# Projection splitting kept on the ScalarE, Q/K/V stores and group loads reordered, and the feed-forward hidden layer and GELU cut into five pieces

A Trainium2 kernel in raw Bass, reviewed for correctness before it was run.

## The reference

~~~python
import numpy as np
import jax
import jax.numpy as jnp
def _softmax(x, axis=-1):
    return jax.nn.softmax(x, axis=axis)
def _gelu(x):
    return jax.nn.gelu(x, approximate=True)
def _silu(x):
    return jax.nn.silu(x)
def _sigmoid(x):
    return jax.nn.sigmoid(x)
def _layernorm(x, axis=-1, eps=1e-05):
    m = jnp.mean(x, axis=axis, keepdims=True)
    v = jnp.var(x, axis=axis, keepdims=True)
    return (x - m) / jnp.sqrt(v + eps)
def _scatter_add(tgt, idx, src, axis=0):
    return tgt.at[idx].add(src)
def _segment_sum(src, seg, n):
    return jax.ops.segment_sum(src, seg, n)
kernel_name = 'mk_sandwich_d1_jaxref_r8_39612c'
def setup_inputs(seed: int=0):
    np.random.seed(seed)
    _w = jnp.asarray
    def _L0_attn_setup():
        import jax, jax.numpy as jnp
        import numpy as np
        from math import sqrt
        EMBED = 128
        HEADS = 16
        key = jax.random.key(seed)
        k1, k2, k3, k4, k5 = jax.random.split(key, 5)
        x = jax.random.normal(k1, (2, 256, EMBED), dtype=jnp.float32)
        s = 1.0 / sqrt(EMBED)
        W_qkv = jax.random.normal(k2, (EMBED, 3 * EMBED), dtype=jnp.float32) * s
        b_qkv = jax.random.normal(k3, (3 * EMBED,), dtype=jnp.float32) * 0.01
        W_out = jax.random.normal(k4, (EMBED, EMBED), dtype=jnp.float32) * s
        b_out = jax.random.normal(k5, (EMBED,), dtype=jnp.float32) * 0.01
        return {'x': x, 'W_qkv': W_qkv, 'b_qkv': b_qkv, 'W_out': W_out, 'b_out': b_out}
    _L0_attn_in = _L0_attn_setup()
    def _L0_ffn_setup():
        import jax, jax.numpy as jnp
        import numpy as np
        D_MODEL = 128
        EXPANSION = 4
        D_HIDDEN = D_MODEL * EXPANSION
        NUM_STAGES = int(np.log2(D_HIDDEN))
        def butterfly(y, weights, dim):
            lead = y.shape[:-1]
            for stage in range(weights.shape[0]):
                s = 2 ** stage
                nb = dim // (2 * s)
                yr = y.reshape(*lead, nb, 2, s)
                a = yr[..., 0, :]
                b = yr[..., 1, :]
                w = weights[stage].reshape(nb, s, 2, 2)
                na = w[..., 0, 0] * a + w[..., 0, 1] * b
                nb2 = w[..., 1, 0] * a + w[..., 1, 1] * b
                y = jnp.stack([na, nb2], axis=-2).reshape(*lead, dim)
            return y
        key = jax.random.key(seed)
        ks = jax.random.split(key, 6)
        B, S = (4, 256)
        x = jax.random.normal(ks[0], (B, S, D_MODEL), jnp.float32)
        W_exp = jax.random.normal(ks[1], (D_MODEL, D_HIDDEN), jnp.float32) * 0.02
        b_exp = jnp.zeros((D_HIDDEN,), jnp.float32)
        up_weights = jax.random.normal(ks[2], (NUM_STAGES, D_HIDDEN // 2, 2, 2), jnp.float32) * 0.02
        up_bias = jnp.zeros((D_HIDDEN,), jnp.float32)
        down_weights = jax.random.normal(ks[3], (NUM_STAGES, D_HIDDEN // 2, 2, 2), jnp.float32) * 0.02
        W_con = jax.random.normal(ks[4], (D_HIDDEN, D_MODEL), jnp.float32) * 0.02
        b_con = jnp.zeros((D_MODEL,), jnp.float32)
        down_bias = jnp.zeros((D_MODEL,), jnp.float32)
        return dict(x=x, W_exp=W_exp, b_exp=b_exp, up_weights=up_weights, up_bias=up_bias, down_weights=down_weights, W_con=W_con, b_con=b_con, down_bias=down_bias)
    _L0_ffn_in = _L0_ffn_setup()
    _d = {'L0_attn_x': _L0_attn_in['x'], 'L0_attn_W_qkv': _L0_attn_in['W_qkv'], 'L0_attn_b_qkv': _L0_attn_in['b_qkv'], 'L0_attn_W_out': _L0_attn_in['W_out'], 'L0_attn_b_out': _L0_attn_in['b_out'], 'L0_ffn_W_exp': _L0_ffn_in['W_exp'], 'L0_ffn_b_exp': _L0_ffn_in['b_exp'], 'L0_ffn_up_weights': _L0_ffn_in['up_weights'], 'L0_ffn_up_bias': _L0_ffn_in['up_bias'], 'L0_ffn_down_weights': _L0_ffn_in['down_weights'], 'L0_ffn_W_con': _L0_ffn_in['W_con'], 'L0_ffn_b_con': _L0_ffn_in['b_con'], 'L0_ffn_down_bias': _L0_ffn_in['down_bias']}
    _x0 = _d['L0_attn_x']
    _d['L0_attn_x'] = jax.random.normal(jax.random.fold_in(jax.random.key(seed), 1), (4, 1024, 128), dtype=_x0.dtype)
    del _x0
    return _d
def reference(L0_attn_x, L0_attn_W_qkv, L0_attn_b_qkv, L0_attn_W_out, L0_attn_b_out, L0_ffn_W_exp, L0_ffn_b_exp, L0_ffn_up_weights, L0_ffn_up_bias, L0_ffn_down_weights, L0_ffn_W_con, L0_ffn_b_con, L0_ffn_down_bias):
    def _L0_attn_ref(x, W_qkv, b_qkv, W_out, b_out):
        import jax, jax.numpy as jnp
        import numpy as np
        from math import sqrt
        EMBED = 128
        HEADS = 16
        B, N, E = x.shape
        H = HEADS
        d = E // H
        qkv = x @ W_qkv + b_qkv
        q, k, v = jnp.split(qkv, 3, axis=2)
        q = q.reshape(B, N, H, d)
        k = k.reshape(B, N, H, d)
        v = v.reshape(B, N, H, d)
        energy = jnp.einsum('bqhe,bkhe->bqhk', q, k)
        attn = jax.nn.softmax(energy, axis=-1) / sqrt(E)
        out = jnp.einsum('bihv,bvhd->bihd', attn, v)
        out = out.reshape(B, N, E)
        return out @ W_out + b_out
    def _L0_ffn_ref(x, W_exp, b_exp, up_weights, up_bias, down_weights, W_con, b_con, down_bias):
        import jax, jax.numpy as jnp
        import numpy as np
        D_MODEL = 128
        EXPANSION = 4
        D_HIDDEN = D_MODEL * EXPANSION
        NUM_STAGES = int(np.log2(D_HIDDEN))
        def butterfly(y, weights, dim):
            lead = y.shape[:-1]
            for stage in range(weights.shape[0]):
                s = 2 ** stage
                nb = dim // (2 * s)
                yr = y.reshape(*lead, nb, 2, s)
                a = yr[..., 0, :]
                b = yr[..., 1, :]
                w = weights[stage].reshape(nb, s, 2, 2)
                na = w[..., 0, 0] * a + w[..., 0, 1] * b
                nb2 = w[..., 1, 0] * a + w[..., 1, 1] * b
                y = jnp.stack([na, nb2], axis=-2).reshape(*lead, dim)
            return y
        h = jnp.einsum('bsd,dh->bsh', x, W_exp) + b_exp
        h = butterfly(h, up_weights, D_HIDDEN)
        h = jax.nn.gelu(h + up_bias, approximate=False)
        h = butterfly(h, down_weights, D_HIDDEN)
        y = jnp.einsum('bsh,hd->bsd', h, W_con) + b_con
        return y + down_bias
    x = L0_attn_x
    x = x + _layernorm(_L0_attn_ref(_layernorm(x, axis=-1), L0_attn_W_qkv, L0_attn_b_qkv, L0_attn_W_out, L0_attn_b_out), axis=-1)
    x = x + _layernorm(_L0_ffn_ref(_layernorm(x, axis=-1), L0_ffn_W_exp, L0_ffn_b_exp, L0_ffn_up_weights, L0_ffn_up_bias, L0_ffn_down_weights, L0_ffn_W_con, L0_ffn_b_con, L0_ffn_down_bias), axis=-1)
    return x
_drawn_inputs = setup_inputs
def setup_inputs(seed=0):
    import zlib
    import numpy as np
    out = dict(_drawn_inputs(seed))
    spreads = {'L0_ffn_b_exp': (0.0, 0.1),
     'L0_ffn_up_bias': (0.0, 0.1),
     'L0_ffn_b_con': (0.0, 0.1),
     'L0_ffn_down_bias': (0.0, 0.1)}
    factors = {'L0_attn_b_qkv': 2.925}
    for name, (base, spread) in spreads.items():
        noise = np.random.default_rng([zlib.crc32(name.encode()), seed]).standard_normal(out[name].shape)
        drawn = base * np.exp(spread * noise) if base else spread * noise
        out[name] = jnp.asarray(drawn.astype(out[name].dtype))
    for name, factor in factors.items():
        out[name] = (out[name] * factor).astype(out[name].dtype)
    return out
~~~

## The kernel before

This version passed the check below.

Parts that the change does not touch are left out, as marked.

~~~python
import math
from contextlib import ExitStack
import numpy as np
import concourse.bass as bass
from concourse import mybir
FP32 = mybir.dt.float32
BF16 = mybir.dt.bfloat16
ALU = mybir.AluOpType
ACT = mybir.ActivationFunctionType
AX = mybir.AxisListType
P = 128
B, N, E = 4, 1024, 128
H = 16
D = E // H
HG = 4
NG = H // HG
GROUPS = B * NG
KT = N // P
TILES = B * KT
QH = N // 2
QT = QH // P
UNITS = GROUPS * 2
PARTS = 3
PROD = PARTS * PARTS * D
ROWS = PROD + PARTS
VW = D + 1
HID = 512
HC = HID // P
STAGES = int(math.log2(HID))
EPS = 1e-5
ONES_BF16 = float(np.array([0x3F803F80], np.uint32).view(np.float32)[0])
ROT = (0, 1, 7)
MW = 96
LEAD = 12
STEPS = KT
TB = 512
BT = TB // P
BLOCKS = B * N // TB
def attention_ffn_kernel(nc, x, w_qkv, b_qkv, w_out, b_out, w_exp, b_exp, up_w, up_b, down_w,
                         w_con, b_con, down_b, out):
    q_dram = nc.dram_tensor("q_parts", (GROUPS, PARTS, D * HG, N), BF16, kind="Internal").ap()
    k_dram = nc.dram_tensor("k_parts", (GROUPS, PARTS, D * HG, N), BF16, kind="Internal").ap()
    v_dram = nc.dram_tensor("v_ones", (GROUPS, P, KT * HG * VW), FP32, kind="Internal").ap()
    o_dram = nc.dram_tensor("o_sums", (GROUPS, 2, HG * VW, QH), FP32, kind="Internal").ap()
    ctx = ExitStack()
    with ctx:
        def sb(name, shape, dt=FP32):
            return ctx.enter_context(nc.sbuf_tensor(name, shape, dt))
        def sem(name):
            return ctx.enter_context(nc.semaphore(name))
# ... lines 51 to 58 left out
        wexp = sb("wexp", [P, HID])
        wcon = sb("wcon", [P, HC, E])
        bexp = sb("bexp", [1, HID])
        upb = sb("upb", [1, HID])
# ... lines 63 to 72 left out
        wst = sb("wst", [P, 2, 4 * HID // 2])
        up_y = sb("up_y", [P, 2, HID])
        dn_y = sb("dn_y", [P, 2, HID])
        row_y = sb("row_y", [1, 2, HID])
        bf_t = sb("bf_t", [P, 2, HID])
        wdn = sb("wdn", [P, HC, E])
        bup = sb("bup", [P, HC])
        x_all = sb("x_all", [P, TILES, E])
        stats = sb("stats", [P, KT, 6])
# ... lines 82 to 95 left out
        qkf = sb("qkf", [P, 2, N])
        qkr = sb("qkr", [P, 2, N])
        osb = qkr[:, :, :].rearrange("p w (c t) -> p (w c) t", t=QH)
        qkp = sb("qkp", [P, 2, PARTS, 2, N], BF16)
        vst = sb("vst", [P, 2, NG, KT, HG, VW])
        o_in = sb("o_in", [2 * HG * VW, 2, 2, TB])
        rec = sb("rec", [P, BT * H])
        att = xn[:, 0:BT, :]
        att_t = xt[:, 0, 0:TB]
        yb = xn[:, BT:2 * BT, :]
        y2 = sb("y2", [P, BT, E])
        x1n = sb("x1n", [P, BT, E])
        x1t = sb("x1t", [P, TB])
        st3 = sb("st3", [P, 3, BT, 6])
        mv3 = sb("mv3", [P, 3, BT, 2])
# ... lines 111 to 114 left out
        zeros = sb("zeros", [P, 2, BT])
        gt = qkf[:, :, :].rearrange("p w (c t) -> p (w c) t", t=TB)
        ps = ctx.enter_context(nc.psum_tensor("ps", [P, 8, 512], FP32))
        w_attn_loaded = sem("w_attn_loaded")
# ... lines 119 to 137 left out
        part1_ready = sem("part1_ready")
        res1_ready = sem("res1_ready")
        part2_ready = sem("part2_ready")
        part3_ready = sem("part3_ready")
        parts_stored = [sem(f"parts_stored{s}") for s in range(2)]
# ... lines 143 to 163 left out
        y_mm = sem("y_mm")
        y_read = sem("y_read")
        st_ready = sem("st_ready")
        mv_pair = sem("mv_pair")
        pool_pair = sem("pool_pair")
        rs_pair = sem("rs_pair")
        y_normed = sem("y_normed")
        x1_ready = sem("x1_ready")
        x1n_ready = sem("x1n_ready")
        x1_tr = sem("x1_tr")
        x1t_ready = sem("x1t_ready")
        h_mm = sem("h_mm")
        gelu_done = sem("gelu_done")
        y2_mm = sem("y2_mm")
        y2_read = sem("y2_read")
        st_out = sem("st_out")
        mv_out = sem("mv_out")
        pool_out = sem("pool_out")
        rs_out = sem("rs_out")
        y2_normed = sem("y2_normed")
        res_ready = sem("res_ready")
        vones_ready = sem("vones_ready")
        lnc_ready = sem("lnc_ready")
        res_stored = [sem(f"res_stored{s}") for s in range(2)]
        block = ctx.enter_context(nc.Block())
        N_ATTN_W, N_FFN_W = 3, 6
        STORES = 2 * PARTS + 1
        KQ = 16 * 3 * PARTS
        MROW = 16
        OST = 16 * HG
        CH = 5
        STEP_IT = 4 * STEPS
        TURNS = UNITS * STEPS // STEP_IT
        TURN_FILLS = 4 * (4 * STEPS + 1)
        assert TURN_FILLS % len(ROT) == 0
        BF_STEPS = 3 * 3 * STAGES + 2
        VECTOR_PART2 = 2
        HBANK = (2, 3, 4, 6)
        def fill_of(c, k):
            return 4 * c + k + (max(c - 2, 0) // STEPS)
        def fill_of_m(u, last=False):
            return fill_of(u * STEPS + STEPS - 1, 3) + 1 + (0 if last else 8)
        @block.sync
        def _(sp):
            for b in range(B):
                sp.dma_start(x_all[:, b * KT:(b + 1) * KT, :],
                             x[b].rearrange("(t p) e -> p t e", p=P)).then_inc(x_loaded[b], 16)
                if b == 0:
                    sp.dma_start(wqkv[:, :], w_qkv).then_inc(w_attn_loaded, 16)
                    sp.dma_start(brow[:, :], b_qkv.rearrange("(o n) -> o n", o=1)).then_inc(w_attn_loaded, 16)
                    sp.dma_start(bv[:, :], b_qkv[2 * E:].partition_broadcast(P)).then_inc(w_attn_loaded, 16)
            sp.dma_start(wout[:, :], w_out).then_inc(w_out_loaded, 16)
            sp.dma_start(bout[:, :], b_out.partition_broadcast(P)).then_inc(w_out_loaded, 16)
            def load_group(slot, group):
                for j in range(PARTS):
                    r = j * PARTS * D
                    for half in range(2):
                        sp.dma_start(qx[r:r + PARTS * D, slot, half, :, :],
                                     q_dram[bass.ds(group, 1), :, :, half * QH:(half + 1) * QH]
                                     .rearrange("o i (e h) t -> (o i e) h t", h=HG)).then_inc(kq_loaded[slot], 16)
                    sp.dma_start(kx[r:r + PARTS * D, slot].rearrange("r h t -> r (h t)"),
                                 k_dram[bass.ds(group, 1), j].rearrange("o (e h) t -> o e (h t)", h=HG)
                                 .to_broadcast([PARTS, D, HG * N])).then_inc(kq_loaded[slot], 16)
            def load_v(slot, group):
                sp.dma_start(vg[:, slot].rearrange("p t h c -> p (t h c)"),
                             v_dram[bass.ds(group, 1)].rearrange("o p f -> (o p) f")).then_inc(v_loaded[slot], 16)
            def load_m_rows(turn, du, last=False):
                sp.wait_ge(max_read, turn * TURN_FILLS + fill_of_m(du, last) + 1)
                slot, half = (du // 2) % 2, du % 2
                sp.dma_start(qx[PROD:ROWS, slot, half, :, :].rearrange("i h t -> i (h t)"),
                             mrow[:, :]).then_inc(m_rows_loaded, 16)
            def store_o(turn, du):
                half = du % 2
                sp.wait_ge(o_bank_free, turn * 4 + du + 2)
                for h in range(HG):
# ... lines 239 to 245 left out
            def store_res(bt, half):
                sp.wait_ge(res_ready, bt * 2 + half + 1)
                sp.dma_start(out[bass.ds(bt, 1), half * TB:(half + 1) * TB, :]
                             .rearrange("o (t p) e -> p (o t) e", p=P),
                             x_all[:, bass.ds((bt * 2 + half) * BT, BT), :]
                             ).then_inc(res_stored[half], 16)
            def turn_dmas(turn, last):
                load_m_rows(turn, 1)
                store_o(turn, 0)
                load_m_rows(turn, 2)
                if not last:
                    sp.wait_ge(exp_scores, turn * 2 * STEP_IT + STEP_IT)
                    load_group(0, turn * 2 + 2)
                store_o(turn, 1)
                if not last:
                    sp.wait_ge(pv_done, turn * STEP_IT + STEP_IT // 2)
                    load_v(0, turn * 2 + 2)
                load_m_rows(turn, 3, last)
                if last:
                    for t in (2, 3):
                        sp.wait_ge(o_tr, t - 1)
                        load_o(t // 2, t % 2)
                store_o(turn, 2)
                if not last:
                    load_m_rows(turn, 4)
                    sp.wait_ge(exp_scores, turn * 2 * STEP_IT + 2 * STEP_IT)
                    load_group(1, turn * 2 + 3)
                store_o(turn, 3)
                if not last:
                    sp.wait_ge(pv_done, turn * STEP_IT + STEP_IT)
                    load_v(1, turn * 2 + 3)
            def store_parts(b):
                s = b % 2
                for i, ready in enumerate((part1_ready, part2_ready, part3_ready)):
                    for w, dst in ((0, q_dram), (1, k_dram)):
                        sp.wait_ge(ready, 2 * b + w + 1)
                        sp.dma_start(dst[b * NG:(b + 1) * NG, i, :, :], qkp[:, s, i, w, :]
                                     ).then_inc(parts_stored[s], 16)
                    if i == 0:
                        sp.wait_ge(v_copied, b + 1)
                        sp.dma_start(v_dram[b * NG:(b + 1) * NG, :, :].rearrange("g p f -> p g f"),
                                     vst[:, s].rearrange("p g t h c -> p g (t h c)")).then_inc(parts_stored[s], 16)
            store_parts(0)
            sp.wait_ge(ones_cleared, 2)
            sp.wait_ge(parts_stored[0], 16 * STORES)
            load_group(0, 0)
            store_parts(1)
            load_v(0, 0)
            load_group(1, 1)
            load_v(1, 1)
            store_parts(2)
            store_parts(3)
            for s in range(2):
                sp.wait_ge(parts_stored[s], 16 * STORES * (B // 2))
            load_m_rows(0, 0)
            with sp.Fori(0, TURNS - 1) as turn:
                turn_dmas(turn, False)
            for half in range(2):
                sp.wait_ge(o_stored[half], OST * 3 * NG)
                load_o(0, half)
            turn_dmas(TURNS - 1, True)
            for t in (4, 5):
                sp.wait_ge(o_tr, t - 1)
                load_o(t // 2, t % 2)
            for half in range(2):
                sp.wait_ge(o_stored[half], OST * GROUPS)
            for t in (6, 7):
                sp.wait_ge(o_tr, t - 1)
                load_o(t // 2, t % 2)
                store_res(0, t % 2)
            with sp.Fori(1, B) as bt:
                for half in range(2):
                    store_res(bt, half)
            for half in range(2):
                sp.wait_ge(res_stored[half], 16 * B)
        @block.gpsimd
        def _(pool):
            nc.gpsimd.memset(ident[:, :], 0.0).then_inc(consts_ready, 1)
            nc.gpsimd.memset(ident_bf[:, :], 0.0).then_inc(consts_ready, 1)
            nc.gpsimd.memset(one[:, :], 1.0).then_inc(consts_ready, 1)
            nc.gpsimd.memset(neghalf[:, :], -0.5).then_inc(consts_ready, 1)
            nc.gpsimd.memset(eps_c[:, :], EPS).then_inc(consts_ready, 1)
            nc.gpsimd.memset(mparts[:, PARTS * HG * QT:], 0.0).then_inc(consts_ready, 1)
            pool.wait_ge(consts_ready, 6)
            nc.gpsimd.memset(mv3[:, :, :, :].rearrange("p n t c -> p (n t c)"), 1.0).then_inc(lnc_ready, 1)
            nc.gpsimd.memset(zeros[:, :, :], 0.0).then_inc(lnc_ready, 1)
            for m in (ident, ident_bf):
                nc.gpsimd.affine_select(out=m[:, :], in_=m[:, :], compare_op=ALU.not_equal, fill=1.0,
# ... lines 334 to 353 left out
            for b in range(B):
                for w in range(2):
                    pool.wait_ge(part2_ready, 2 * b + w + 1)
                    if b > 0 or w > 0:
                        pool.wait_ge(part3_ready, 2 * b + w)
                    nc.gpsimd.tensor_tensor(qkp[:, b % 2, 2, w, :], qkr[:, w, :], qkp[:, b % 2, 1, w, :],
                                            ALU.subtract).then_inc(part3_ready, 1)
            steps = [0]
# ... lines 362 to 385 left out
            for n in range(2 * STAGES):
# ... lines 387 to 389 left out
                if n < STAGES:
                    butterfly(wexp[:, :] if k == 0 else up_y[:, (k + 1) % 2, :], up_y[:, k % 2, :], w,
                              2 ** k, P, False)
                    butterfly(bexp[:, :] if k == 0 else row_y[:, (k + 1) % 2, :], row_y[:, k % 2, :], w[0:1, :],
# ... lines 394 to 402 left out
            def scales(norms, n, ready, local, done, used, value):
                rows = len(range(*norms.indices(3)))
                pool.wait_ge(ready, n + 1)
                nc.gpsimd.tensor_tensor(ve3[:, norms, :], mv3[:, norms, :, 1],
# ... lines 407 to 442 left out
        def _(act):
            act.dma_start(wexp[:, :], w_exp).then_inc(w_ffn_loaded, 16)
            act.dma_start(wcon[:, :, :], w_con.rearrange("(c p) e -> p c e", p=P)).then_inc(w_ffn_loaded, 16)
            act.dma_start(bexp[:, :], b_exp.rearrange("(o n) -> o n", o=1)).then_inc(w_ffn_loaded, 16)
            act.dma_start(upb[:, :], up_b.rearrange("(o n) -> o n", o=1)).then_inc(w_ffn_loaded, 16)
            act.dma_start(bcon[:, :], b_con.partition_broadcast(P)).then_inc(w_ffn_loaded, 16)
            act.dma_start(bdown[:, :], down_b.partition_broadcast(P)).then_inc(w_ffn_loaded, 16)
            act.wait_ge(consts_ready, 8)
            nc.scalar.copy(first_use[:, :], one[:, :])
            def copy_xt(b):
                for k in range(2):
                    act.wait_ge(xt_mm, 2 * b + k + 1)
                    nc.scalar.copy(xt[:, b % 2, k * 512:(k + 1) * 512], ps[:, k, :]).then_inc(xt_ready, 1)
            def add_bias(b, w):
                act.wait_ge(qk_mm, 2 * b + w + 1)
                if b > 0:
                    act.wait_ge(res1_ready, 2 * b + w - 1)
                nc.scalar.activation(qkf[:, w, :].rearrange("p (k n) -> p k n", k=2),
                                     ps[:, 2 + 2 * w:4 + 2 * w, :], ACT.Identity,
                                     bias=bqk[:, w:w + 1]).then_inc(qkf_ready, 1)
            def part1(b, w):
                act.wait_ge(qkf_ready, 2 * b + w + 1)
                if b > 1:
                    act.wait_ge(parts_stored[b % 2], 16 * STORES * (b // 2))
                nc.scalar.copy(qkp[:, b % 2, 0, w, :], qkf[:, w, :]).then_inc(part1_ready, 1)
            def part2(b, w):
                act.wait_ge(res1_ready, 2 * b + w + 1)
                nc.scalar.copy(qkp[:, b % 2, 1, w, :], qkr[:, w, :]).then_inc(part2_ready, 1)
            copy_xt(0)
            act.wait_ge(setup_copied, 1)
            for b in range(B):
                add_bias(b, 0)
                part1(b, 0)
                add_bias(b, 1)
                if b + 1 < B:
                    copy_xt(b + 1)
                part1(b, 1)
                if b < VECTOR_PART2:
                    part2(b, 0)
                    part2(b, 1)
            act.wait_ge(setup_mm, 2)
            nc.scalar.copy(dn_y[:, 1, :], ps[:, 0, :]).then_inc(setup_copied, 1)
            def copy_o(turn, du):
                act.wait_ge(pv_done, turn * STEP_IT + STEPS * (du + 1))
                if du == 3:
                    act.wait_ge(o_stored[0], turn * (2 * OST) + 2 * OST)
                    act.wait_ge(o_stored[1], turn * (2 * OST) + OST)
                nc.scalar.copy(osb[:, du, :], ps[:, 6, :]).then_inc(o_bank_free, 1)
            def weights(turn):
                for s in range(STEP_IT):
                    if s % STEPS == 1 and s > 1:
                        copy_o(turn, s // STEPS - 1)
                    for j in range(2):
                        n = 2 * s + j
                        act.wait_ge(exp_scores, turn * 2 * STEP_IT + n + 1)
                        if j == 0 and s > 1:
                            act.wait_ge(pv_done, turn * STEP_IT + s - 1)
                        nc.scalar.activation(pr[:, n % 4, :, :], ps[:, 2 + 2 * j:4 + 2 * j, :],
                                             ACT.Exp).then_inc(exp_done, 1)
                copy_o(turn, 3)
            act.wait_ge(o_bank_free, 1)
            with act.Fori(0, TURNS - 1) as turn:
                weights(turn)
            weights(TURNS - 1)
            act.wait_ge(ffn_w_ready, 2)
            def copy_x1(t):
                act.wait_ge(x1_tr, t + 1)
                nc.scalar.copy(x1t[:, :], ps[:, 7, :]).then_inc(x1t_ready, 1)
            def gelu(t, c):
                act.wait_ge(h_mm, t * HC + c + 1)
                nc.scalar.activation(gt[:, c, :], ps[:, HBANK[c], :], ACT.Gelu,
                                     bias=bup[:, c:c + 1]).then_inc(gelu_done, 1)
            def copy_att(t):
                act.wait_ge(att_tr, t + 1)
                nc.scalar.copy(att_t[:, :], ps[:, 7, :]).then_inc(att_t_ready, 1)
            def norm0(k):
                act.wait_ge(rs_pair, k + 3)
                for tt in range(BT):
                    last = nc.scalar.activation(x1n[:, tt, :], x_all[:, bass.ds((k + 1) * BT + tt, 1), :]
                                                .rearrange("p o e -> p (o e)"), ACT.Identity,
                                                bias=nb3[:, 0, tt:tt + 1], scale=rs3[:, 0, tt:tt + 1])
                last.then_inc(x1n_ready, 1)
            def norm2(t):
                act.wait_ge(rs_out, t + 1)
                for tt in range(BT):
                    last = nc.scalar.activation(y2[:, tt, :], y2[:, tt, :], ACT.Identity,
                                                bias=nb3[:, 2, tt:tt + 1], scale=rs3[:, 2, tt:tt + 1])
                last.then_inc(y2_normed, 1)
            def turn_act(k, front, mid, ffn, back):
                if ffn:
                    for c in range(HC):
                        gelu(k, c)
                if front:
                    copy_att(k + 3)
                if mid:
                    norm0(k)
                    copy_x1(k + 1)
                if back:
                    norm2(k - 1)
            copy_x1(0)
            turn_act(0, True, True, True, False)
            with act.Fori(1, BLOCKS - 3) as k:
                turn_act(k, True, True, True, True)
            for k in range(BLOCKS - 3, BLOCKS):
                turn_act(k, False, k + 1 < BLOCKS, k < BLOCKS, True)
        @block.vector
        def _(dve):
            def batch_stats(b):
                dve.wait_ge(x_loaded[b], 16)
                if b > 0:
                    dve.wait_ge(mv_ready, b)
                for t in range(KT):
                    last = nc.vector.bn_stats(stats[:, t, :], x_all[:, b * KT + t, :])
                last.then_inc(stats_ready, 1)
                dve.wait_ge(stats_ready, b + 1)
                for t in range(KT):
                    last = nc.vector.bn_aggr(mv[:, b % 2, t, :], stats[:, t, :])
                last.then_inc(mv_ready, 1)
            def batch_xn(b):
                dve.wait_ge(rstd_ready, b + 1)
                dve.wait_ge(mv_ready, b + 1)
                if b > 0:
                    dve.wait_ge(xt_mm, 2 * b)
                for t in range(KT):
                    last = nc.vector.tensor_scalar(xn[:, t, :], x_all[:, b * KT + t, :], mv[:, b % 2, t, 0:1],
                                                   rstd[:, b % 2, t:t + 1], ALU.subtract, ALU.mult)
                last.then_inc(xn_ready, 1)
            batch_stats(0)
            dve.wait_ge(w_attn_loaded, 16 * N_ATTN_W)
            for w in range(2):
                nc.vector.tensor_copy(wqk[:, w, :].rearrange("p (g e h) -> p g e h", e=D, h=HG),
                                      wqkv[:, w * E:(w + 1) * E].rearrange("p (g h e) -> p g e h", e=D, h=HG)
                                      ).then_inc(perm_ready, 1)
                nc.vector.tensor_copy(brow_qk[:, w, :].rearrange("p (g e h) -> p g e h", e=D, h=HG),
                                      brow[:, w * E:(w + 1) * E].rearrange("p (g h e) -> p g e h", e=D, h=HG)
                                      ).then_inc(perm_ready, 1)
            batch_xn(0)
            dve.wait_ge(setup_mm, 1)
            nc.vector.tensor_copy(bqk[:, :], ps[:, 7, 0:2]).then_inc(setup_copied, 1)
            batch_stats(1)
            batch_xn(1)
            batch_stats(2)
            def residual(b, w):
                dve.wait_ge(part1_ready, 2 * b + w + 1)
                if b > 0:
                    dve.wait_ge(part2_ready, 2 * b + w - 1)
                    dve.wait_ge(part3_ready, 2 * b + w - 1)
                nc.vector.tensor_tensor(qkr[:, w, :], qkf[:, w, :], qkp[:, b % 2, 0, w, :],
                                        ALU.subtract).then_inc(res1_ready, 1)
                if b >= VECTOR_PART2:
                    dve.wait_ge(res1_ready, 2 * b + w + 1)
                    nc.vector.tensor_copy(qkp[:, b % 2, 1, w, :], qkr[:, w, :]).then_inc(part2_ready, 1)
            dve.wait_ge(vones_ready, 1)
            for b in range(B):
                s = b % 2
                residual(b, 0)
                if b == 0:
                    batch_stats(3)
                residual(b, 1)
                if b + 2 < B:
                    batch_xn(b + 2)
                dve.wait_ge(v_mm, b + 1)
                if b > 1:
                    dve.wait_ge(parts_stored[s], 16 * STORES * (b // 2))
                for t in range(KT):
                    last = nc.vector.tensor_tensor(
                        vst[:, s, :, t, :, 0:D],
                        ps[:, 6 + t // 4, (t % 4) * P:(t % 4 + 1) * P].rearrange("p (g h e) -> p g h e", h=HG, e=D),
                        bv[:, :].rearrange("p (g h e) -> p g h e", h=HG, e=D), ALU.add)
                last.then_inc(v_copied, 1)
            def split_maxima(turn, du, step):
                if step == 0:
                    dve.wait_ge(max_read, turn * TURN_FILLS + fill_of(du * STEPS + STEPS - 1, 3) + 1)
                    ins = nc.vector.tensor_reduce(negm[:, :], mx[:, du % 2, :, :], AX.X, ALU.max, negate=True)
                else:
                    dve.wait_ge(mchain, turn * (4 * CH) + du * CH + step)
                if step == 1:
                    ins = nc.vector.tensor_copy(mparts[:, 0:HG * QT], negm[:, :])
                if step == 2:
                    ins = nc.vector.tensor_tensor(mres[:, :], negm[:, :], mparts[:, 0:HG * QT], ALU.subtract)
                if step == 3:
                    ins = nc.vector.tensor_copy(mparts[:, HG * QT:2 * HG * QT], mres[:, :])
                if step == 4:
                    ins = nc.vector.tensor_tensor(mparts[:, 2 * HG * QT:3 * HG * QT], mres[:, :],
                                                  mparts[:, HG * QT:2 * HG * QT], ALU.subtract)
                ins.then_inc(mchain, 1)
            def copy_m(turn, du, last=False):
                n = fill_of_m(du, last)
# ... lines 631 to 660 left out
            nc.vector.tensor_copy(wdn[:, :, :].rearrange("p c e -> p (c e)"), ps[:, 7, :]).then_inc(ffn_w_ready, 1)
            nc.vector.tensor_copy(bup[:, :], ps[:, 0, 0:HC]).then_inc(ffn_w_ready, 1)
            def divide(t):
                dve.wait_ge(o_tr, t + 1)
# ... lines 665 to 757 left out
            nc.vector.tensor_tensor(x_all[:, (BLOCKS - 1) * BT:, :], x_all[:, (BLOCKS - 1) * BT:, :], y2[:, :, :],
                                    ALU.add).then_inc(res_ready, 1)
        @block.tensor
        def _(pe):
            pe.wait_ge(perm_ready, 4)
            pe.wait_ge(consts_ready, 8)
            for w in range(2):
                last = nc.tensor.matmul(ps[:, 7, w:w + 1], brow_qk[0:1, w, :], one[:, :], start=True, stop=True)
            last.then_inc(setup_mm, 1)
            def transpose_xn(b):
                pe.wait_ge(xn_ready, b + 1)
                for t in range(KT):
                    last = nc.tensor.transpose(ps[:, t // 4, (t % 4) * P:(t % 4 + 1) * P], xn[:, t, :], ident[:, :])
                    if t % 4 == 3:
                        last.then_inc(xt_mm, 1)
            transpose_xn(0)
            for b in range(B):
                pe.wait_ge(xt_ready, 2 * b + 2)
                for w in range(2):
                    if b > 0:
                        pe.wait_ge(qkf_ready, 2 * b + w - 1)
                    for k in range(2):
                        last = nc.tensor.matmul(ps[:, 2 + 2 * w + k, :], wqk[:, w, :],
                                                xt[:, b % 2, k * 512:(k + 1) * 512], start=True, stop=True)
                    last.then_inc(qk_mm, 1)
# ... lines 783 to 788 left out
                for t in range(KT):
                    last = nc.tensor.matmul(ps[:, 6 + t // 4, (t % 4) * P:(t % 4 + 1) * P],
                                            xt[:, b % 2, t * P:(t + 1) * P], wqkv[:, 2 * E:3 * E],
                                            start=True, stop=True)
                last.then_inc(v_mm, 1)
            pe.wait_ge(w_ffn_loaded, 16 * N_FFN_W)
            for c in range(HC):
                last = nc.tensor.transpose(ps[:, 0, c * P:(c + 1) * P], wcon[:, c, :], ident[:, :])
            last.then_inc(setup_mm, 1)
            pe.wait_ge(setup_copied, 2)
            pe.wait_ge(qkf_ready, 2 * B)
            pe.wait_ge(v_copied, B)
            def transpose_m(turn, du, last=False):
                n = fill_of_m(du, last)
                pe.wait_ge(mchain, turn * (4 * CH) + (du + 1) * CH)
                pe.wait_ge(max_read, turn * TURN_FILLS + n - 2)
                nc.tensor.transpose(ps[:, ROT[n % 3], :].bitcast(BF16)[0:MW, 0:P], mparts[:, :],
                                    ident_bf[:, :]).then_inc(max_scores, 1)
            def max_fill(turn, c, k):
# ... lines 808 to 812 left out
                if n > 2:
                    pe.wait_ge(max_read, turn * TURN_FILLS + n - 2)
                nc.tensor.matmul(ps[:, ROT[n % 3], :], qx[0:PROD, slot, qhalf, h, qt * P:(qt + 1) * P],
                                 kx[0:PROD, slot, h, half * 512:(half + 1) * 512],
                                 start=True, stop=True).then_inc(max_scores, 1)
                if r == 1 and k == 3 and c > 1:
                    transpose_m(turn, c // STEPS - 1)
            def score_pair(turn, s, j):
# ... lines 821 to 825 left out
                for h in range(2):
                    last = nc.tensor.matmul(ps[:, 2 + 2 * j + h, :], kx[0:ROWS, slot, 2 * j + h, kt * P:(kt + 1) * P],
                                            qx[0:ROWS, slot, half, 2 * j + h, :],
                                            start=True, stop=True)
                last.then_inc(exp_scores, 1)
            def weigh_v(turn, s):
# ... lines 832 to 837 left out
                for h in range(HG):
                    last = nc.tensor.matmul(ps[32 * h:32 * h + VW, 6, :], vg[:, slot, kt, h, :],
                                            pr[:, 2 * (s % 2) + h // 2, h % 2, :],
                                            start=(kt == 0), stop=(kt == STEPS - 1))
# ... lines 842 to 868 left out
            def feedforward_weights():
                pe.wait_ge(w_out_loaded, 32)
                pe.wait_ge(bf_step, BF_STEPS)
                pe.wait_ge(max_read, TURN_FILLS * TURNS)
                for c in range(HC):
                    last = nc.tensor.transpose(ps[:, 7, c * P:(c + 1) * P], dn_y[:, 0, c * P:(c + 1) * P],
                                               ident[:, :])
                last.then_inc(ffn_mm, 1)
                for c in range(HC):
                    last = nc.tensor.matmul(ps[:, 0, c:c + 1], row_y[0:1, 1, c * P:(c + 1) * P], one[:, :],
                                            start=True, stop=True)
                last.then_inc(ffn_mm, 1)
            def untranspose(t, slot, use, first=False):
# ... lines 882 to 887 left out
                for tt in range(BT):
                    for j in range(2):
                        c = (tt % 2) * 2 * rows + j * rows
                        last = nc.tensor.transpose(ps[:, tt // 2, c:c + rows], o_in[:, slot, j, tt * P:(tt + 1) * P],
                                                   ident[0:rows, 0:rows])
                last.then_inc(o_tr, 1)
            def transpose_att(t):
                pe.wait_ge(att_ready, t + 1)
                for tt in range(BT):
                    last = nc.tensor.transpose(ps[:, 7, tt * P:(tt + 1) * P], att[:, tt, :], ident[:, :])
                last.then_inc(att_tr, 1)
            def project_out(t):
                pe.wait_ge(att_t_ready, t + 1)
                for tt in range(BT):
                    last = nc.tensor.matmul(ps[:, 0, tt * P:(tt + 1) * P], att_t[:, tt * P:(tt + 1) * P], wout[:, :],
                                            start=True, stop=True)
                last.then_inc(y_mm, 1)
            def beside_attention(n):
                if n == 0:
                    feedforward_weights()
                elif 1 <= n <= 9 and n % 3 == 1:
                    t = n // 3
                    untranspose(t, t % 2, t // 2, first=t == 0)
                elif 1 <= n <= 9 and n % 3 == 2:
                    transpose_att(n // 3)
                elif 1 <= n < 9:
                    project_out(n // 3 - 1)
            for c in range(LEAD):
                for k in range(4):
                    max_fill(0, c, k)
            with pe.Fori(0, TURNS - 1) as turn:
                turn_pe(turn, False)
            turn_pe(TURNS - 1, True)
            project_out(2)
            pe.wait_ge(exp_done, 2 * STEP_IT * TURNS)
            pe.wait_ge(o_bank_free, UNITS + 1)
            def transpose_x1(t):
                pe.wait_ge(x1n_ready, t + 1)
                for tt in range(BT):
                    last = nc.tensor.transpose(ps[:, 7, tt * P:(tt + 1) * P], x1n[:, tt, :], ident[:, :])
                last.then_inc(x1_tr, 1)
            def hidden(t, c):
                if c == 0:
                    pe.wait_ge(x1t_ready, t + 1)
                nc.tensor.matmul(ps[:, HBANK[c], :], up_y[:, 0, c * P:(c + 1) * P], x1t[:, :],
                                 start=True, stop=True).then_inc(h_mm, 1)
            def contract(t, tt):
                for c in range(HC):
                    last = nc.tensor.matmul(ps[:, 5, tt * P:(tt + 1) * P], gt[:, c, tt * P:(tt + 1) * P],
                                            wdn[:, c, :], start=(c == 0), stop=(c == HC - 1))
                return last
            def turn_pe_ffn(k, front, slot, use, first=False, last=False):
                hidden(k, 0)
                hidden(k, 1)
                if front:
                    untranspose(k + 3, slot, use)
                hidden(k, 2)
                hidden(k, 3)
                if front:
                    transpose_att(k + 3)
                pe.wait_ge(gelu_done, k * HC + HC)
                if not first:
                    pe.wait_ge(y2_read, k)
                contract(k, 0)
                contract(k, 1)
                if front:
                    project_out(k + 3)
                contract(k, 2)
                if not last:
                    transpose_x1(k + 1)
                contract(k, 3).then_inc(y2_mm, 1)
            transpose_x1(0)
            turn_pe_ffn(0, True, 1, 1, first=True)
            with pe.Fori(0, (BLOCKS - 4) // 2) as i:
                turn_pe_ffn(i * 2 + 1, True, 0, i + 2)
                turn_pe_ffn(i * 2 + 2, True, 1, i + 2)
            for k in range(BLOCKS - 3, BLOCKS):
                turn_pe_ffn(k, False, 0, 0, last=k == BLOCKS - 1)
    return nc
NAMES = ["L0_attn_x", "L0_attn_W_qkv", "L0_attn_b_qkv", "L0_attn_W_out", "L0_attn_b_out", "L0_ffn_W_exp",
         "L0_ffn_b_exp", "L0_ffn_up_weights", "L0_ffn_up_bias", "L0_ffn_down_weights", "L0_ffn_W_con",
         "L0_ffn_b_con", "L0_ffn_down_bias"]
def kernel(**inputs):
    import concourse.bacc as bacc
    from concourse.bass_utils import run_bass_kernel_spmd
    nc = bacc.Bacc("TRN2", target_bir_lowering=False, num_devices=1)
    arrays, args = {}, []
    for name in NAMES:
        a = np.ascontiguousarray(inputs[name])
        arrays[name] = a
        args.append(nc.dram_tensor(name, a.shape, mybir.dt.from_np(a.dtype), kind="ExternalInput").ap())
    out = nc.dram_tensor("out", (B, N, E), FP32, kind="ExternalOutput").ap()
    attention_ffn_kernel(nc, *args, out)
    got = run_bass_kernel_spmd(nc, [arrays], core_ids=[0])
    return got.results[0]["out"]
~~~

## The change

The second bf16 part of Q and K is now copied by the ScalarE for every batch, which frees the VectorE in the projection phase. The sync queue stores the parts of later batches ahead of loads that are not needed yet. In the feed-forward phase the last hidden chunk is computed and passed through GELU in two halves of 256 tokens. The first two output tiles can then be contracted while the second half is still in the activation.

~~~diff
--- before.py
+++ after.py
@@ -196,10 +196,10 @@
         TURNS = UNITS * STEPS // STEP_IT
         TURN_FILLS = 4 * (4 * STEPS + 1)
         assert TURN_FILLS % len(ROT) == 0
         BF_STEPS = 3 * 3 * STAGES + 2
-        VECTOR_PART2 = 2
         HBANK = (2, 3, 4, 6)
+        PIECES = [(c, 0, TB) for c in range(HC - 1)] + [(HC - 1, h * TB // 2, TB // 2) for h in range(2)]
         def fill_of(c, k):
             return 4 * c + k + (max(c - 2, 0) // STEPS)
         def fill_of_m(u, last=False):
             return fill_of(u * STEPS + STEPS - 1, 3) + 1 + (0 if last else 8)
@@ -285,17 +285,17 @@
                         sp.wait_ge(v_copied, b + 1)
                         sp.dma_start(v_dram[b * NG:(b + 1) * NG, :, :].rearrange("g p f -> p g f"),
                                      vst[:, s].rearrange("p g t h c -> p g (t h c)")).then_inc(parts_stored[s], 16)
             store_parts(0)
+            store_parts(1)
             sp.wait_ge(ones_cleared, 2)
             sp.wait_ge(parts_stored[0], 16 * STORES)
             load_group(0, 0)
-            store_parts(1)
             load_v(0, 0)
+            store_parts(2)
+            store_parts(3)
             load_group(1, 1)
             load_v(1, 1)
-            store_parts(2)
-            store_parts(3)
             for s in range(2):
                 sp.wait_ge(parts_stored[s], 16 * STORES * (B // 2))
             load_m_rows(0, 0)
             with sp.Fori(0, TURNS - 1) as turn:
@@ -476,11 +476,10 @@
                 add_bias(b, 1)
                 if b + 1 < B:
                     copy_xt(b + 1)
                 part1(b, 1)
-                if b < VECTOR_PART2:
-                    part2(b, 0)
-                    part2(b, 1)
+                part2(b, 0)
+                part2(b, 1)
             act.wait_ge(setup_mm, 2)
             nc.scalar.copy(dn_y[:, 1, :], ps[:, 0, :]).then_inc(setup_copied, 1)
             def copy_o(turn, du):
                 act.wait_ge(pv_done, turn * STEP_IT + STEPS * (du + 1))
@@ -507,11 +506,12 @@
             act.wait_ge(ffn_w_ready, 2)
             def copy_x1(t):
                 act.wait_ge(x1_tr, t + 1)
                 nc.scalar.copy(x1t[:, :], ps[:, 7, :]).then_inc(x1t_ready, 1)
-            def gelu(t, c):
-                act.wait_ge(h_mm, t * HC + c + 1)
-                nc.scalar.activation(gt[:, c, :], ps[:, HBANK[c], :], ACT.Gelu,
+            def gelu(t, i):
+                c, start, n = PIECES[i]
+                act.wait_ge(h_mm, t * len(PIECES) + i + 1)
+                nc.scalar.activation(gt[:, c, start:start + n], ps[:, HBANK[c], start:start + n], ACT.Gelu,
                                      bias=bup[:, c:c + 1]).then_inc(gelu_done, 1)
             def copy_att(t):
                 act.wait_ge(att_tr, t + 1)
                 nc.scalar.copy(att_t[:, :], ps[:, 7, :]).then_inc(att_t_ready, 1)
@@ -529,10 +529,10 @@
                                                 bias=nb3[:, 2, tt:tt + 1], scale=rs3[:, 2, tt:tt + 1])
                 last.then_inc(y2_normed, 1)
             def turn_act(k, front, mid, ffn, back):
                 if ffn:
-                    for c in range(HC):
-                        gelu(k, c)
+                    for i in range(len(PIECES)):
+                        gelu(k, i)
                 if front:
                     copy_att(k + 3)
                 if mid:
                     norm0(k)
@@ -588,11 +588,8 @@
                     dve.wait_ge(part2_ready, 2 * b + w - 1)
                     dve.wait_ge(part3_ready, 2 * b + w - 1)
                 nc.vector.tensor_tensor(qkr[:, w, :], qkf[:, w, :], qkp[:, b % 2, 0, w, :],
                                         ALU.subtract).then_inc(res1_ready, 1)
-                if b >= VECTOR_PART2:
-                    dve.wait_ge(res1_ready, 2 * b + w + 1)
-                    nc.vector.tensor_copy(qkp[:, b % 2, 1, w, :], qkr[:, w, :]).then_inc(part2_ready, 1)
             dve.wait_ge(vones_ready, 1)
             for b in range(B):
                 s = b % 2
                 residual(b, 0)
@@ -925,12 +922,14 @@
                 pe.wait_ge(x1n_ready, t + 1)
                 for tt in range(BT):
                     last = nc.tensor.transpose(ps[:, 7, tt * P:(tt + 1) * P], x1n[:, tt, :], ident[:, :])
                 last.then_inc(x1_tr, 1)
-            def hidden(t, c):
-                if c == 0:
+            def hidden(t, i):
+                c, start, n = PIECES[i]
+                if i == 0:
                     pe.wait_ge(x1t_ready, t + 1)
-                nc.tensor.matmul(ps[:, HBANK[c], :], up_y[:, 0, c * P:(c + 1) * P], x1t[:, :],
+                nc.tensor.matmul(ps[:, HBANK[c], start:start + n], up_y[:, 0, c * P:(c + 1) * P],
+                                 x1t[:, start:start + n],
                                  start=True, stop=True).then_inc(h_mm, 1)
             def contract(t, tt):
                 for c in range(HC):
                     last = nc.tensor.matmul(ps[:, 5, tt * P:(tt + 1) * P], gt[:, c, tt * P:(tt + 1) * P],
@@ -942,17 +941,19 @@
                 if front:
                     untranspose(k + 3, slot, use)
                 hidden(k, 2)
                 hidden(k, 3)
+                hidden(k, 4)
                 if front:
                     transpose_att(k + 3)
-                pe.wait_ge(gelu_done, k * HC + HC)
+                pe.wait_ge(gelu_done, k * len(PIECES) + len(PIECES) - 1)
                 if not first:
                     pe.wait_ge(y2_read, k)
                 contract(k, 0)
                 contract(k, 1)
                 if front:
                     project_out(k + 3)
+                pe.wait_ge(gelu_done, (k + 1) * len(PIECES))
                 contract(k, 2)
                 if not last:
                     transpose_x1(k + 1)
                 contract(k, 3).then_inc(y2_mm, 1)
~~~

## The check

The check is the build for the chip, then a run in the instruction-level simulator with its race detector on. The run must end, and the outputs must be finite and agree with the reference within bounds. The ways it can end:

A. it passes
B. a data race: two accesses to the same memory (SBUF, PSUM or DRAM) that nothing orders, a PSUM bank conflict among them
C. a semaphore race: a wait that different increments can meet, or an increment or clear that is not ordered with a wait and can change what the wait sees
D. deadlock or hang: instructions wait on each other for ever, whether the build finds the cycle, the simulator stops, or the run times out
E. NaN or inf turns up in an output or on the way
F. wrong values: finite, but they differ from the reference by more than the check allows
G. a read of memory that was never written or still holds another tile's data, or an access out of bounds
H. the build refuses the kernel: no space, an operand or instruction that the hardware rules do not allow, or a check of the builder such as low-precision accumulation
I. the chip stops the program with an error

## The review, before the run

**Part 2 on ScalarE.** `part2(b, w)` waits for `res1_ready` at 2b+w+1. The residual needs `part1_ready`, which ACT gives earlier in the same trip, and the previous batch's `part2_ready` and `part3_ready`. No cycle results. `copy_xt(b + 1)` needs xn from an earlier DVE trip, so it does not wait on this trip's part 2.

Reuse of `qkp[:, b % 2, 1, w, :]` is ordered. `part1` has already waited on the same engine for `parts_stored[b % 2]` at 16·7·(b//2), which covers all seven stores of batch b−2. All eight `part2_ready` increments now come from one engine.

**Store and load order.** No load moves ahead of anything it needs. Groups 0 and 1 both belong to batch 0, and the wait `parts_stored[0] >= 112` still precedes their loads. Batch 2's increments on that semaphore come after it. Producing batches 1 to 3 needs none of these loads, because PE enters attention only after `v_copied` reaches B. `load_m_rows(0, 0)` still follows both full `parts_stored` waits. `copy_o`, which overwrites the `qkr` storage through `osb`, therefore stays behind the last part-3 store.

**Feed-forward counts.** `PIECES` is (0,0,512), (1,0,512), (2,0,512), (3,0,256), (3,256,256). PE gives five `h_mm` increments per block and ACT five `gelu_done`. `gelu(t, i)` waits for 5t+i+1, which is right.
- `contract` of tiles 0 and 1 reads columns 0–255, so 5k+4 suffices. Tiles 2 and 3 wait for 5(k+1).
- `gt` reuse: GELU of the next block waits on a hidden matmul issued after the old contraction, and matmuls complete in order.
- `x1t` reuse: `copy_x1(k + 1)` follows all five GELUs of block k, and hence all five matmuls.
- Reuse of the hidden banks by block k+1 is safe, since PE has waited for every GELU of block k.
- `project_out(k + 3)` needs `copy_att`, which follows GELU piece 4 on ACT. That GELU needs only `hidden(k, 4)`, already issued, so there is no deadlock.

**Least trusted place: bank 6 inside one block.** Pieces 3 and 4 both have c=3, and `HBANK = (2, 3, 4, 6)` sends both to bank 6. PE issues `hidden(k, 3)` into columns 0–255 and directly afterwards `hidden(k, 4)` into columns 256–511. ACT's `gelu(k, 3)` waits only for `h_mm >= 5k+4`, the increment of `hidden(k, 3)`. It may then read `ps[:, 6, 0:256]` while PE writes `ps[:, 6, 256:512]`. No wait orders that read against the second matmul in either direction.

The columns are disjoint, but the bank and all four quadrants are the same. The Trainium skill's PSUM page says that a TensorE write and a ScalarE access to one bank and quadrant collide even at disjoint columns, and that guarding must be by bank. Before the change each hidden chunk filled a whole bank before ACT was released. The visible neighbours keep that habit: `contract` signals once after all of bank 5, and `transpose_xn` once per bank.

Earlier GELU work on ACT does not close the window reliably. It may delay `gelu(k, 3)`, but delay is not order. Once the GELU of chunk 2 ends, ACT is free as soon as the first half is written, with the second half possibly still streaming.

**Values.** `start=True` on the second half clears written-bits over the bank, not data. The first half is already complete and nothing accumulates onto it. Without the collision the numbers would be unchanged. Shapes and slices agree, and every `gt` column is written before it is read.

A repair would put the two halves in different banks, or make `gelu(k, 3)` wait for 5k+5. Remaining doubt: the detector might compare only bytes, or an unseen line might still count four GELUs per block.

A 22%, B 70%, C 2%, D 2%, E 0.5%, F 1.5%, G 0.5%, H 1%, I 0.5%.

Forecast: B

## The result

The version failed with a data race.

~~~text
PsumBankConflict: PSUM bank conflict (core 0): Activation READ(ps) and the earlier PE WRITE(ps) both use PSUM bank 6, partitions 0-31, and nothing orders them: the earlier instruction is PE instruction #3263 and engine Activation is only synchronized with PE instructions through #3262. Two engines may not access one 2048-byte PSUM bank within the same 32-partition quadrant at the same time, reads included and whether or not their bytes overlap (here partitions 0-127 on PE and 0-127 on Activation): the bank is one single-ported RAM per partition and the hardware does not arbitrate. On trn2 the NEFF runs to completion and NRT reports TRAINIUM_NC_ERROR_TYPE_PSUM_COLLISION (NRT_EXEC_COMPLETED_WITH_ERR, code 1004), a colliding read can return corrupted data and a colliding Activation or DVE write is mostly dropped; measured for every pairing of a PE write, an Activation read or write and a DVE read or write in one block, clean across quadrants and across banks. Order the two with a semaphore wait, or put them on different banks. (neuron-cc's scheduler fences such pairs, in a pass concourse does not run; Tile serializes the accesses to each PSUM bank.)
Prior Instruction I-4997 :  PE Matmult out=[dt.float32@ps_set+3328:[[4096, 128], [1, 256]]] in=[dt.float32@x1t_set+256:[[512, 128], [1, 256]], dt.float32@up_y_set+384:[[1024, 128], [1, 128]]] start_tensor_calc=True stop_tensor_calc=True tile_size=(128, 128) tile_position=(0, 0)  update:S[h_mm]++1
Current Instruction I-1483 : ACT Activation wait:S[h_mm]>=4 out=[dt.float32@qkf_set+1536:[[2048, 128], [1, 256]]] in=[dt.float32@ps_set+3072:[[4096, 128], [1, 256]], dt.float32@bup_set+3:[[4, 128], [1, 1]], 1, 0] func=ActivationFunctionType.Gelu  update:S[gelu_done]++1
~~~

## The repair

A later version passed the same check. Against the failing version:

~~~diff
--- before.py
+++ after.py
@@ -191,20 +191,19 @@
         KQ = 16 * 3 * PARTS
         MROW = 16
         OST = 16 * HG
         CH = 5
         STEP_IT = 4 * STEPS
         TURNS = UNITS * STEPS // STEP_IT
         TURN_FILLS = 4 * (4 * STEPS + 1)
         assert TURN_FILLS % len(ROT) == 0
         BF_STEPS = 3 * 3 * STAGES + 2
-        HBANK = (2, 3, 4, 6)
-        PIECES = [(c, 0, TB) for c in range(HC - 1)] + [(HC - 1, h * TB // 2, TB // 2) for h in range(2)]
+        PIECES = [(0, 0, TB, 2), (1, 0, TB, 3), (2, 0, TB, 4), (3, 0, TB // 2, 6), (3, TB // 2, TB // 2, 2)]
         def fill_of(c, k):
             return 4 * c + k + (max(c - 2, 0) // STEPS)
         def fill_of_m(u, last=False):
             return fill_of(u * STEPS + STEPS - 1, 3) + 1 + (0 if last else 8)
         @block.sync
         def _(sp):
             for b in range(B):
                 sp.dma_start(x_all[:, b * KT:(b + 1) * KT, :],
                              x[b].rearrange("(t p) e -> p t e", p=P)).then_inc(x_loaded[b], 16)
@@ -502,21 +501,21 @@
             act.wait_ge(o_bank_free, 1)
             with act.Fori(0, TURNS - 1) as turn:
                 weights(turn)
             weights(TURNS - 1)
             act.wait_ge(ffn_w_ready, 2)
             def copy_x1(t):
                 act.wait_ge(x1_tr, t + 1)
                 nc.scalar.copy(x1t[:, :], ps[:, 7, :]).then_inc(x1t_ready, 1)
             def gelu(t, i):
-                c, start, n = PIECES[i]
+                c, start, n, bank = PIECES[i]
                 act.wait_ge(h_mm, t * len(PIECES) + i + 1)
-                nc.scalar.activation(gt[:, c, start:start + n], ps[:, HBANK[c], start:start + n], ACT.Gelu,
+                nc.scalar.activation(gt[:, c, start:start + n], ps[:, bank, start:start + n], ACT.Gelu,
                                      bias=bup[:, c:c + 1]).then_inc(gelu_done, 1)
             def copy_att(t):
                 act.wait_ge(att_tr, t + 1)
                 nc.scalar.copy(att_t[:, :], ps[:, 7, :]).then_inc(att_t_ready, 1)
             def norm0(k):
                 act.wait_ge(rs_pair, k + 3)
                 for tt in range(BT):
                     last = nc.scalar.activation(x1n[:, tt, :], x_all[:, bass.ds((k + 1) * BT + tt, 1), :]
                                                 .rearrange("p o e -> p (o e)"), ACT.Identity,
@@ -918,22 +917,24 @@
             project_out(2)
             pe.wait_ge(exp_done, 2 * STEP_IT * TURNS)
             pe.wait_ge(o_bank_free, UNITS + 1)
             def transpose_x1(t):
                 pe.wait_ge(x1n_ready, t + 1)
                 for tt in range(BT):
                     last = nc.tensor.transpose(ps[:, 7, tt * P:(tt + 1) * P], x1n[:, tt, :], ident[:, :])
                 last.then_inc(x1_tr, 1)
             def hidden(t, i):
-                c, start, n = PIECES[i]
+                c, start, n, bank = PIECES[i]
                 if i == 0:
                     pe.wait_ge(x1t_ready, t + 1)
-                nc.tensor.matmul(ps[:, HBANK[c], start:start + n], up_y[:, 0, c * P:(c + 1) * P],
+                if i == 4:
+                    pe.wait_ge(gelu_done, t * len(PIECES) + 1)
+                nc.tensor.matmul(ps[:, bank, start:start + n], up_y[:, 0, c * P:(c + 1) * P],
                                  x1t[:, start:start + n],
                                  start=True, stop=True).then_inc(h_mm, 1)
             def contract(t, tt):
                 for c in range(HC):
                     last = nc.tensor.matmul(ps[:, 5, tt * P:(tt + 1) * P], gt[:, c, tt * P:(tt + 1) * P],
                                             wdn[:, c, :], start=(c == 0), stop=(c == HC - 1))
                 return last
             def turn_pe_ffn(k, front, slot, use, first=False, last=False):
                 hidden(k, 0)
~~~

## Which parts matter

Each of these was run through the same check:

- only the part of the repair at lines 511 to 513 (from `c, start, n = PIECES[i]`) of the failing version: was refused by the build ("ValueError: not enough values to unpack (expected 4, got 3) /   line 442, in attention_ffn_kernel: @block.scalar /   line 543, in _: turn_act(0, True, True, True, False)")
- only the part of the repair at lines 927 to 930 (from `c, start, n = PIECES[i]`) of the failing version: was refused by the build ("ValueError: not enough values to unpack (expected 4, got 3) /   line 757, in attention_ffn_kernel: @block.tensor /   line 963, in _: turn_pe_ffn(0, True, 1, 1, first=True)")
- the repair without its part at lines 200 to 201 (from `HBANK = (2, 3, 4, 6)`) of the failing version: was refused by the build ("ValueError: not enough values to unpack (expected 4, got 3) /   line 442, in attention_ffn_kernel: @block.scalar /   line 543, in _: turn_act(0, True, True, True, False)")

## Why

**The fault.** The table that cuts the hidden layer into pieces puts two pieces into one PSUM bank:

`PIECES = [(c, 0, TB) for c in range(HC - 1)] + [(HC - 1, h * TB // 2, TB // 2) for h in range(2)]`

Both of the last two pieces have c = 3, and `HBANK = (2, 3, 4, 6)` sends both to bank 6. PE issues `hidden(k, 3)` into columns 0–255 and `hidden(k, 4)` into columns 256–511, with no wait between them. ACT's `gelu(k, 3)` waits with `act.wait_ge(h_mm, t * len(PIECES) + i + 1)`. For piece 3 that is 5k+4, the increment of `hidden(k, 3)`. The increment of `hidden(k, 4)` is 5k+5, and nothing before that read asks for it. Nor does PE wait for `gelu(k, 3)` before issuing the second half.

**The message, counted out.** `wait:S[h_mm]>=4` is 5·0+3+1, so the reader is `gelu(0, 3)`. It reads from `ps_set+3072`, and 3072 = 6·512 is the start of bank 6. Its output `qkf_set+1536` is `gt` chunk 3. The earlier write starts at `ps_set+3328`, which is 3072+256. It uses `x1t_set+256` and `up_y_set+384` (3·128), so it is `hidden(0, 4)`. ACT is synchronized through PE instruction #3262, and the write is #3263, the next one. The bytes are disjoint, but the bank and the partitions are shared, and that is the detector's unit. The code repeats the pattern in every block; the message shows block 0.

Before the change, each of the four hidden matmuls filled its own bank, and one increment released that whole bank to ACT.

**The repair.** The new table carries the bank in each entry: `(3, 0, TB // 2, 6), (3, TB // 2, TB // 2, 2)`. With piece 4 in bank 2, `gelu(k, 3)` reads a bank that no later matmul of the block writes. Bank 2 held piece 0, so PE gets a new wait before piece 4:

`pe.wait_ge(gelu_done, t * len(PIECES) + 1)`

It orders the write to bank 2 after the read of piece 0. It cannot deadlock by itself: piece 0's matmul was issued first in the block, and its GELU is the first of ACT's turn. `gelu(k, 4)` reads bank 2 after `h_mm` reaches 5k+5. Block k+1 writes banks 2 and 6 only after PE's existing wait for `(k + 1) * len(PIECES)`. The pair is now separated by bank and the new sharing of bank 2 is ordered, so this is a cure and not a silenced check.

The replacement of `HBANK[c]` by `bank` and the wider unpacking carry the table into both engines. Removing `HBANK` itself is tidying.

**The part runs.** All three partial versions were refused by the build with "not enough values to unpack (expected 4, got 3)". They show that the four-value unpacking needs the new table. They do not separate the bank move from the new wait. That the move without the wait would leave PE's piece 4 in conflict with the read of piece 0 follows from the code; it is not run.

The ScalarE part-2 copies and the reordered stores and loads stay untouched in the repaired version, which passes, so they did not cause this failure.

**Not settled.** Making `gelu(k, 3)` wait for 5k+5 would also order the pair by the code; not run. The evidence does not show whether the detector would have reported other pairs after this one.

## On a chip

It can do harm on a chip: the Trainium skill's PSUM page and the tool message say that a TensorE write and a ScalarE read overlapping in one bank and quadrant raise `PSUM_COLLISION`, end the run with status 1004 and can corrupt the read, disjoint columns included. Whether the two instructions would overlap in time here is not shown, since ACT may still be busy with the GELU of chunk 2 while the second half is written.

## The review in hindsight

The review was right. The deciding step was to look up both last pieces in `HBANK`, find bank 6 twice, and compare the wait 5k+4 with the second half's increment 5k+5. It then judged the pair by bank and quadrant and did not let the disjoint columns excuse it. It also refused to treat ACT's earlier GELU work as an ordering. Its doubt that the detector might compare only bytes is settled by the message, which says that overlap of bytes does not matter.

One flaw lies in the suggested repair. "Put the two halves in different banks" leaves out that the feed-forward phase already uses all eight banks: 0 and 1 in `untranspose`, 2, 3, 4 and 6 in `hidden`, 5 in `contract`, 7 in the other transposes. Any move therefore needs an ordering against that bank's present user. The real repair supplies it with the wait on `gelu_done` before piece 4. The other suggestion, a wait for 5k+5, needs no such addition by the code; not run.

## What to carry to other kernels

When one matmul output is cut into pieces with a semaphore step each, map every piece to its PSUM bank and quadrants. If two pieces share a bank and a quadrant, the reader of the first must wait for the write of the second, or the second write must wait for that read, even though their columns are disjoint. When a piece moves to another bank, find that bank's last reader and order the new write after it, and check that the bank's next write is ordered after the read of the moved piece.
